# A change to a kernel

A Trainium2 kernel in raw Bass for eight cores. Each change is traced through the code before it is run; then its result is given, and at the end why.

## The inputs

From the reference program:

~~~python
kernel_name = 'mk_prb_d2_jaxref_1024_3c4736'
~~~

The reference program's inputs, by name, type and shape, before any split over the cores:

~~~text
L0_attn_x: float32 [8, 2048, 1024]
L0_attn_gamma: float32 [1024]
L0_attn_w_q: float32 [1024, 128]
L0_attn_w_kv: float32 [1024, 256]
L0_attn_w_out: float32 [128, 1024]
L0_ffn_Wr: float32 [1024, 8]
L0_ffn_br: float32 [8]
L0_ffn_W1: float32 [8, 1024, 4096]
L0_ffn_b1: float32 [8, 4096]
L0_ffn_W2: float32 [8, 4096, 1024]
L0_ffn_b2: float32 [8, 1024]
L1_attn_W_Q: float32 [32, 1024, 32]
L1_attn_W_K: float32 [32, 1024, 32]
L1_attn_W_V: float32 [2048, 1024, 1]
L1_attn_W_O: float32 [2048, 1, 1024]
L1_attn_b_Q: float32 [32, 32]
L1_attn_b_K: float32 [32, 32]
L1_attn_b_V: float32 [2048, 1]
L1_attn_virtual_k: float32 [16, 32, 32]
L1_attn_virtual_v: float32 [16, 2048, 1]
L1_ffn_W1: float32 [4096, 1024]
L1_ffn_b1: float32 [4096]
L1_ffn_W2: float32 [1024, 4096]
L1_ffn_b2: float32 [1024]
~~~

## The kernel

This version passes the check below. Parts that the changes do not touch are left out, as marked.

~~~python
import numpy as np
import ml_dtypes
from contextlib import ExitStack
import concourse.bass as bass
import concourse.mybir as mybir
from concourse.bass_utils import run_bass_kernel_spmd
F32 = mybir.dt.float32
BF16 = mybir.dt.bfloat16
I32 = mybir.dt.int32
U8 = mybir.dt.uint8
AX = mybir.AxisListType.X
OP = mybir.AluOpType
ACT = mybir.ActivationFunctionType
D = 1024
DT = 8
VKV = 16
# ... lines 17 to 20 left out
L1QSC = 32.0 ** -0.5
bfdt = ml_dtypes.bfloat16
SLOTS = 128
# ... lines 24 to 64 left out
CSHAPES = dict(ident32=(128, 128, F32), ident16=(128, 128, BF16),
# ... lines 66 to 72 left out
T = 2048
NT = T // 128
NCH = T // 512
def build():
# ... lines 77 to 89 left out
    wqf1 = dt("L1_WQ", [D, D], F32, kind="ExternalInput").ap()
    wkf1 = dt("L1_WK", [D, D], F32, kind="ExternalInput").ap()
# ... lines 92 to 96 left out
    vk1 = dt("L1_vk", [D, VKV], F32, kind="ExternalInput").ap()
    vv1_in = dt("L1_vv", [VKV, 2048], F32, kind="ExternalInput").ap()
# ... lines 99 to 105 left out
    sin_in = dt("c_sin", [128, T], F32, kind="ExternalInput").ap()
    cos_in = dt("c_cos", [128, T], F32, kind="ExternalInput").ap()
# ... lines 108 to 112 left out
    q_sc = dt("q_sc", [8, 128, T], BF16, kind="Internal").ap()
    k_sc = dt("k_sc", [8, 128, T + VKV], BF16, kind="Internal").ap()
    v_sc = dt("v_sc", [8, 128, NT + 1, 260], BF16, kind="Internal").ap()
# ... lines 116 to 121 left out
    def sbl(st, name, shape, ty, **kw):
        count[0] += 1
        return st.enter_context(nc.sbuf_tensor(f"{name}_{count[0]}", list(shape), ty, **kw))
    live_sems = []
    def sem(name):
        live_sems.append(nc.alloc_semaphore(name=name))
        return live_sems[-1]
# ... lines 129 to 133 left out
    xnT = sbl(st_xn, "xnT", (128, DT, T), BF16, side="right")
    acc = sbl(st_acc, "acc", (128, NT, D), F32, side="right")
    consts = {nm: sbl(es, "s_" + nm, (p_, f_), ty) for nm, (p_, f_, ty) in CSHAPES.items()}
# ... lines 137 to 142 left out
    bq_c = sbl(es, "bq_c", (128, 8), F32)
    bk_c = sbl(es, "bk_c", (128, 8), F32)
# ... lines 145 to 152 left out
    PS = [pA[:, 0:512], pA[:, 512:1024], pB[:, 0:512], pB[:, 512:1024],
          pC[:, 0:512], pC[:, 512:1024], pD[:, 0:512], pD[:, 512:1024]]
    PSB = [p.bitcast(BF16) for p in PS]
    ident32, ident16 = consts["ident32"], consts["ident16"]
    ones_row_bf, ones_row_f32 = consts["ones_row_bf"], consts["ones_row_f32"]
# ... lines 158 to 160 left out
        p_tr, v_ev, v_dr = sem("su_tr"), sem("su_ev"), sem("su_dr")
# ... lines 162 to 175 left out
                def _(sp):
                    for nm in CSHAPES:
                        sp.dma_start(out=consts[nm][:], in_=ci[nm]).then_inc(d_const, 16)
                    sp.wait_ge(v_z, 1)
                    nr = NTILE * SLOTS // 128
                    sp.dma_start(out=xs.rearrange("(p r) d -> p r d", p=128),
                                 in_=zrow[:].rearrange("p (o d) -> p o d", o=1).broadcast_to([128, nr, D])
                                 ).then_inc(d_z, 16)
                    sp.wait_ge(d_const, 16 * len(CSHAPES))
                    sp.wait_ge(d_z, 16)
                @block.gpsimd
                def _(pool):
                    pool.dma_start(out=graw[:], in_=g0).then_inc(d_par, 16)
                    pool.dma_start(out=wqf[:, :, 0:128],
                                   in_=wq0.rearrange("(a p) m -> p a m", p=128)).then_inc(d_par, 16)
                    pool.dma_start(out=wqf[:, :, 128:384],
                                   in_=wkv0.rearrange("(a p) m -> p a m", p=128)).then_inc(d_par, 16)
                    pool.dma_start(out=wrT[:], in_=wr0T.rearrange("e (a p) -> e a p", p=128)
                                   ).then_inc(d_par, 16)
                    pool.dma_start(out=bqrow[:, 0, :], in_=bq1).then_inc(d_par, 16)
                    pool.dma_start(out=bqrow[:, 1, :], in_=bk1).then_inc(d_par, 16)
                    pool.dma_start(out=b1frow[:], in_=b1_1).then_inc(d_par, 16)
                    pool.dma_start(out=br_b[:], in_=br0).then_inc(d_br, 16)
                    pool.wait_ge(d_br, 16)
                @block.tensor
                def _(pe):
                    pe.wait_ge(d_const, 16 * len(CSHAPES))
                    pe.wait_ge(d_par, 16 * 7)
                    for k, (src, dst, p_) in enumerate(todo):
                        if k >= 2:
                            pe.wait_ge(v_ev, k - 1)
                        pe.matmul(PS[k % 2][:, 0:p_], lhsT=src, rhs=ident32[0:p_, 0:p_],
                                  start=True, stop=True).then_inc(p_tr, 1)
                @block.vector
                def _(dve):
                    dve.memset(zrow[:], 0.0).then_inc(v_z, 1)
                    for k, (src, dst, p_) in enumerate(todo):
                        dve.wait_ge(p_tr, k + 1)
                        dve.tensor_copy(dst, PS[k % 2][:, 0:p_]).then_inc(v_ev, 1)
                    dve.wait_ge(d_par, 16 * 7)
                    dve.wait_ge(v_ev, len(todo))
                    for a in range(DT):
                        dve.tensor_scalar(out=wq_b[:, a, :], in0=wqf[:, a, 0:128],
                                          scalar1=gamma_c[:, a:a + 1], scalar2=QSC,
                                          op0=OP.mult, op1=OP.mult)
                        dve.tensor_scalar(out=wkv_b[:, a, :], in0=wqf[:, a, 128:384],
                                          scalar1=gamma_c[:, a:a + 1], scalar2=None, op0=OP.mult)
                    dve.tensor_copy(wr_b[:], wrtmp[:]).then_inc(v_dr, 1)
# ... lines 224 to 246 left out
                def _(sp):
                    for g in range(4):
                        sp.dma_start(out=acc[:, 4 * g:4 * g + 4, :], in_=srcv[:, 4 * g:4 * g + 4, :]
                                     ).then_inc(d_x[g], 16)
                    for i in range(NT):
                        if first:
                            sp.wait_ge(a_xn, i + 1)
                            sp.dma_start(out=xn_rows[i * 128:(i + 1) * 128, :], in_=xnb[:, i % 4, :]
                                         ).then_inc(d_st[i % 4], 16)
                        else:
                            sp.wait_ge(v_acc, i + 1)
                            sp.dma_start(out=o_out[i * 128:(i + 1) * 128, :], in_=acc[:, i, :]
                                         ).then_inc(d_st[i % 4], 16)
                    for j in range(4):
                        sp.wait_ge(d_st[j], 16 * NT // 4)
                if not first:
                    @block.gpsimd
                    def _(pool):
                        for i in range(NT):
                            if i >= 4:
                                pool.wait_ge(v_acc, i - 3)
                            pool.indirect_dma_start(
                                out=yg[:, i % 4, :], out_offset=None, in_=ys[:, :],
                                in_offset=bass.IndirectOffsetOnAxis(ap=slot_i[:, i:i + 1], axis=0)
                                ).then_inc(d_y[i % 4], 16)
# ... lines 272 to 365 left out
    def phase_l0_qkv(qT, kT, vT, S_full):
        p_q, v_q = sem("q_p"), sem("q_v")
        with nc.Block() as block:
            @block.tensor
            def _(pe):
                for c in range(NCH):
                    for wi in range(3):
                        g = c * 3 + wi
                        if g >= 4:
                            pe.wait_ge(v_q, g - 3)
                        for a in range(DT):
                            lhsT = wq_b[:, a, :] if wi == 0 else wkv_b[:, a, (wi - 1) * 128:wi * 128]
                            ins = pe.matmul(PS[g % 4], lhsT=lhsT, rhs=xnT[:, a, c * 512:(c + 1) * 512],
                                            start=(a == 0), stop=(a == DT - 1))
                        ins.then_inc(p_q, 1)
            @block.vector
            def _(dve):
                for c in range(NCH):
                    for wi in range(3):
                        g = c * 3 + wi
                        dve.wait_ge(p_q, g + 1)
                        dve.tensor_tensor(out=(qT, kT, vT)[wi][:, c * 512:(c + 1) * 512], in0=PS[g % 4],
                                          in1=S_full[:, c * 512:(c + 1) * 512],
                                          op=OP.mult).then_inc(v_q, 1)
    def phase_l0_state(qT, kT, vT, q_aug, q_tok, kvA, kvB, kvC):
        v_one, d_qa = sem("st_one"), sem("st_qa")
# ... lines 392 to 394 left out
        with ExitStack() as st:
# ... lines 396 to 401 left out
            with nc.Block() as block:
                @block.sync
                def _(sp):
                    for h in range(8):
                        sp.dma_start(out=q_aug[1:17, h, :], in_=qT[h * 16:(h + 1) * 16, :]
                                     ).then_inc(d_qa, 16)
                    sp.wait_ge(d_qa, 16 * 8)
                @block.vector
                def _(dve):
                    dve.memset(q_aug[0:1, :, :], 1.0)
                    dve.memset(k_tok[:, :, :, 0:1], 1.0)
                    dve.memset(v_tok[:, :, :, 0:1], 1.0).then_inc(v_one, 1)
# ... lines 414 to 423 left out
                    for i in range(NT):
# ... lines 425 to 430 left out
                        for j in range(16):
                            ins = dve.tensor_tensor(
                                out=kf2[:, i % 2, :, j * 16:(j + 1) * 16], in0=ksc[:],
                                in1=ksc[:, :, j:j + 1].broadcast_to([128, 8, 16]), op=OP.mult)
                        ins.then_inc(v_kf, 1)
                    for h in range(8):
                        for pi, (lo, hi, dst) in enumerate(parts):
                            g = h * 3 + pi
                            dve.wait_ge(p_kt, g + 1)
                            dve.tensor_copy(dst[:, h, :], PS[g % 2][0:(hi - lo), 0:17]).then_inc(v_kt, 1)
                @block.tensor
                def _(pe):
# ... lines 443 to 449 left out
                    pe.wait_ge(v_one, 1)
                    pe.wait_ge(v_tk, 3 * NT)
                    for i in range(NT):
                        pe.wait_ge(v_kf, i + 1)
                        for h in range(8):
                            pe.matmul(kvps[h][:, 0:17], lhsT=v_tok[:, i, h, :], rhs=k_tok[:, i, h, :],
                                      start=(i == 0), stop=False)
                            ins = pe.matmul(kvps[h][:, 17:273], lhsT=v_tok[:, i, h, :],
                                            rhs=kf2[:, i % 2, h, :], start=False, stop=(i == NT - 1))
                        ins.then_inc(p_kv, 1)
# ... lines 460 to 468 left out
                def _(act):
                    act.wait_ge(p_kv, NT)
                    for h in range(8):
                        act.copy(kvS[:, h, :], kvps[h]).then_inc(a_kv, 1)
    def phase_l0_out(q_aug, q_tok, kvA, kvB, kvC):
        d_wo, v_wz, v_qf, p_qt, v_qt = (sem("o_dwo"), sem("o_wz"), sem("o_vqf"), sem("o_pqt"), sem("o_vqt"))
        p_o, a_o, d_den = sem("o_po"), sem("o_ao"), [sem("o_dd0"), sem("o_dd1")]
        v_rc, p_b, v_sc, p_w, v_w = sem("o_rc"), sem("o_pb"), sem("o_sc"), sem("o_pw"), sem("o_vw")
        sel8 = consts["sel8"]
        with ExitStack() as st:
# ... lines 479 to 486 left out
            with nc.Block() as block:
                @block.gpsimd
                def _(pool):
                    pool.dma_start(out=wout2[1:17, :, :], in_=wo0.rearrange("(h e) m -> e h m", e=16),
                                   allow_slow_non_contiguous=True).then_inc(d_wo, 16)
                @block.sync
                def _(sp):
                    for g in range(8 * NCH):
                        sp.wait_ge(a_o, g + 1)
                        if g >= 8 and g % 8 == 0:
                            sp.wait_ge(v_rc, g // 8)
                        sp.dma_start(out=denL[g % 8:g % 8 + 1, :], in_=recS[0:1, g % 2, :]
                                     ).then_inc(d_den[g % 2], 16)
                @block.vector
                def _(dve):
                    dve.memset(wout2[0:1, :, :], 0.0).then_inc(v_wz, 1)
                    for c in range(NCH):
                        for jj in range(5):
                            if jj < 4:
# ... lines 506 to 513 left out
                                for j in range(16):
                                    ins = dve.tensor_tensor(
                                        out=qf2[:, jj % 2, :, j * 16:(j + 1) * 16], in0=qsc[:],
                                        in1=qsc[:, :, j:j + 1].broadcast_to([128, 8, 16]), op=OP.mult)
                                ins.then_inc(v_qf, 1)
# ... lines 519 to 535 left out
                        for h in range(8):
# ... lines 537 to 539 left out
                            dve.tensor_tensor(out=outS[:, h, :], in0=outS[:, h, :],
                                              in1=PS[4 + h % 2][0:17, :], op=OP.mult).then_inc(v_sc, 1)
                        for t in range(4):
                            for dch in range(2):
# ... lines 544 to 546 left out
                                dve.tensor_tensor(out=aslc, in0=aslc, in1=PS[6 + g % 2],
                                                  op=OP.add).then_inc(v_w, 1)
                @block.tensor
                def _(pe):
                    for c in range(NCH):
# ... lines 552 to 573 left out
                        for h in range(8):
                            g = 8 * c + h
                            if g >= 2:
                                pe.wait_ge(v_sc, g - 1)
                            pe.matmul(PS[4 + h % 2][0:17, :], lhsT=sel8[:, h * 17:(h + 1) * 17],
                                      rhs=recLb[:], start=True, stop=True).then_inc(p_b, 1)
                        pe.wait_ge(v_sc, 8 * (c + 1))
                        pe.wait_ge(d_wo, 16)
                        pe.wait_ge(v_wz, 1)
                        for t in range(4):
                            for dch in range(2):
# ... lines 585 to 587 left out
                                for h in range(8):
                                    ins = pe.matmul(PS[6 + g % 2], lhsT=outS[:, h, t * 128:(t + 1) * 128],
                                                    rhs=wout2[:, h, dch * 512:(dch + 1) * 512],
                                                    start=(h == 0), stop=(h == 7))
                                ins.then_inc(p_w, 1)
                @block.scalar
                def _(act):
                    for c in range(NCH):
                        for h in range(8):
                            g = 8 * c + h
                            act.wait_ge(p_o, g + 1)
                            if h == 0 and c >= 1:
                                act.wait_ge(p_w, 8 * c)
                            if g >= 2:
                                act.wait_ge(d_den[g % 2], 16 * (g // 2))
                            act.copy(outS[:, h, :], PS[2 + h % 2][0:17, :])
                            act.copy(recS[0:1, h % 2, :], PS[2 + h % 2][0:1, :]).then_inc(a_o, 1)
    def phase_route():
        d_rc, d_xr, d_sp = sem("r_dc"), sem("r_dxr"), sem("r_dsp")
        d_sc = [sem(f"r_dsc{j}") for j in range(4)]
        p_lg, v_df, a_ex, v_oh, p_rk, v_sl, v_tb = (sem("r_plg"), sem("r_vdf"), sem("r_aex"), sem("r_voh"),
                                                    sem("r_prk"), sem("r_vsl"), sem("r_vtb"))
        with ExitStack() as st:
# ... lines 611 to 635 left out
            with nc.Block() as block:
                @block.sync
                def _(sp):
                    for nm in RSHAPES:
                        sp.dma_start(out=rc[nm][:], in_=ci[nm]).then_inc(d_rc, 16)
                    sp.dma_start(out=xn_tok[:], in_=xn_rows.rearrange("(i p) d -> p i d", p=128)
                                 ).then_inc(d_xr, 16)
                    sp.dma_start(out=o_out.rearrange("(i p) d -> p i d", p=128), in_=acc[:]).then_inc(d_sp, 16)
                    sp.wait_ge(d_sp, 16)
                @block.tensor
                def _(pe):
                    for i in range(NT):
# ... lines 648 to 651 left out
                        ins = pe.matmul(psl, lhsT=ones_row_bf[:], rhs=br_b[:], start=False, stop=True)
                    ins.then_inc(p_lg, 1)
# ... lines 654 to 662 left out
                    for i in range(NT):
                        ins = pe.matmul(PS[2][:, 0:8], lhsT=rc["ones_sq_bf"][:], rhs=ohb[:, i, :],
                                        start=(i == 0), stop=(i == NT - 1))
                    ins.then_inc(p_rk, 1)
                @block.scalar
                def _(act):
                    act.wait_ge(v_df, 1)
                    act.activation(ex[:], df[:], ACT.Exp).then_inc(a_ex, 1)
                @block.vector
                def _(dve):
# ... lines 673 to 742 left out
                    dve.tensor_scalar(out=etab_i[0:1, 2, :], in0=et[0:1, 1:NTILE + 1], scalar1=16384.0, scalar2=None,
                                      op0=OP.mult).then_inc(v_tb, 1)
                @block.gpsimd
                def _(pool):
                    pool.wait_ge(d_xr, 16)
                    pool.wait_ge(v_sl, 1)
                    for i in range(NT):
                        if i >= 4:
                            pool.wait_ge(d_sc[i % 4], 16 * (i // 4))
                        pool.indirect_dma_start(
                            out=xs[:, :], out_offset=bass.IndirectOffsetOnAxis(ap=slot_i[:, i:i + 1], axis=0),
                            in_=xn_tok[:, i, :], in_offset=None).then_inc(d_sc[i % 4], 16)
                    for j in range(4):
                        pool.wait_ge(d_sc[j], 16 * NT // 4)
    def phase_moe():
# ... lines 758 to 764 left out
        with ExitStack() as st:
# ... lines 766 to 789 left out
            with nc.Block() as block:
# ... lines 791 to 856 left out
                def _(pe):
                    def turn(t):
# ... lines 859 to 863 left out
                        for a in range(DT):
                            ins = pe.transpose(PSB[3][:, a * 128:(a + 1) * 128],
                                               xr[:, t % 2, a * 128:(a + 1) * 128], ident16[:])
                        ins.then_inc(p_x, 1)
                    turn(0)
                    for u in range(8 * NTILE + 1):
                        if u < 8 * NTILE:
# ... lines 871 to 876 left out
                            for f in range(4):
                                for a in range(DT):
                                    ins = pe.matmul(PS[u % 3][:, f * SLOTS:(f + 1) * SLOTS],
                                                    lhsT=W1b[:, c, a, f * 128:(f + 1) * 128],
                                                    rhs=xsT[:, t % 2, a, :], start=(a == 0), stop=(a == DT - 1))
                            ins.then_inc(p_1, 1)
                        if u >= 1:
# ... lines 884 to 891 left out
                            for dch in range(2):
# ... lines 893 to 896 left out
                                for f in range(4):
                                    ins = pe.matmul(ps, lhsT=h[:, w % 3, f, :],
                                                    rhs=W2b[:, c, f, dch * 512:(dch + 1) * 512],
                                                    start=False, stop=(c == 7 and f == 3))
                                ins.then_inc(p_2, 1)
                            if c == 3 and t + 1 < NTILE:
                                turn(t + 1)
                            if t == 4 and c == 0:
                                pe.wait_ge(v_rd, 1)
                                pe.matmul(PS[3][:, 0:2], lhsT=consts["ones_sq_f32"][:], rhs=redc[:, 32:34],
                                          start=True, stop=True).then_inc(p_rd, 1)
                @block.scalar
                def _(act):
                    for u in range(8 * NTILE):
                        t, c = u // 8, u % 8
                        if c == 0:
                            act.wait_ge(d_b1[t % 2], 16 * (t // 2 + 1))
                        if u >= 3:
                            act.wait_ge(p_2, 2 * (u - 2))
                        act.wait_ge(p_1, u + 1)
                        for f in range(4):
                            ins = act.activation(h[:, u % 3, f, :], PS[u % 3][:, f * SLOTS:(f + 1) * SLOTS],
                                                 ACT.Relu, bias=b1t[:, t % 2, 4 * c + f:4 * c + f + 1])
                        ins.then_inc(a_1, 1)
                        if u < 32:
                            act.wait_ge(d_t[u % 2], 16 * (u // 2 + 1))
                            if u >= 1:
                                act.wait_ge(a_ab, u)
                            act.activation(ttmp[:], wbuf[:, u % 2, :], ACT.Abs,
                                           accum_out=redc[:, u:u + 1]).then_inc(a_ab, 1)
                @block.vector
                def _(dve):
                    def take(t):
# ... lines 930 to 932 left out
                        dve.tensor_copy(xsT[:, t % 2, :, :], PSB[3].rearrange("p (a s) -> p a s", a=DT)
                                        ).then_inc(v_x, 1)
                    take(0)
                    for t in range(NTILE):
                        if t == 4:
                            dve.wait_ge(a_ab, 32)
                            dve.tensor_reduce(redc[:, 32:33], redc[:, 0:16], AX, OP.add)
                            dve.tensor_reduce(redc[:, 33:34], redc[:, 16:32], AX, OP.add).then_inc(v_rd, 1)
                            dve.wait_ge(p_rd, 1)
                            dve.tensor_scalar(out=thr[:, :, 0], in0=PS[3][:, 0:2], scalar1=1.0 / float(1024 * 4096),
                                              scalar2=1e-8, op0=OP.mult, op1=OP.max)
                            dve.drain()
                            dve.tensor_scalar(out=thr[:, :, 0], in0=thr[:, :, 0], scalar1=0.5, scalar2=None,
                                              op0=OP.mult)
                            dve.drain()
                            dve.tensor_scalar(out=thr[:, :, 1], in0=thr[:, :, 0], scalar1=-1.0, scalar2=None,
                                              op0=OP.mult).then_inc(v_th, 1)
# ... lines 950 to 960 left out
                            dve.tensor_scalar(out=ttmp[:], in0=wbuf[:, u % 2, :], scalar1=thr[:, wi, 1:2],
                                              scalar2=None, op0=OP.is_lt)
                            if k >= 2:
                                dve.wait_ge(d_ts[k % 2], 16 * (k // 2))
                            dve.drain()
                            dve.scalar_tensor_tensor(out=tbuf[:, k % 2, :], in0=wbuf[:, u % 2, :],
                                                     scalar=thr[:, wi, 0:1], in1=ttmp[:], op0=OP.is_gt,
                                                     op1=OP.subtract).then_inc(v_tt, 1)
                        for k in range(2):
                            dve.wait_ge(p_2, 16 * t + 14 + k + 1)
                            if t >= 2 and k == 0:
# ... lines 972 to 1120 stand in the diff
        d_w1 = [sem(f"x_dw1{s}") for s in range(2)]
        d_wo = [sem(f"x_dwo{j}") for j in range(6)]
        d_den, d_o = [sem("x_dd0"), sem("x_dd1")], [sem("x_do0"), sem("x_do1")]
        v_sh, p_s, a_e, v_m, p_v = sem("x_vsh"), sem("x_ps"), sem("x_ae"), sem("x_vm"), sem("x_pv")
        v_zc, v_rc, p_rb, v_zn = sem("x_vzc"), sem("x_vrc"), sem("x_prb"), sem("x_vzn")
        p_1, a_1, p_o, v_o, p_wf = sem("x_p1"), sem("x_a1"), sem("x_po"), sem("x_vo"), sem("x_pwf")
        def units(c):
            full = [[(k, 128, 0, 0, 512, None)] for k in range(4 * c)]
            return full + [[(4 * c, 128, 0, 0, 512, 16)], [(4 * c + 1, 128, 0, 112, 400, 0)],
                           [(4 * c + 2, 128, 0, 240, 272, 0), (4 * c + 3, 128, 272, 368, 144, 0),
                            (4 * c + 4, VKV, 416, 496, 16, 0)]]
# ... lines 1132 to 1151 left out
        def piece(c, m):
            if c >= 1:
                if m < 32:
                    return "scale", m, 0, 1
# ... lines 1156 to 1159 left out
        with ExitStack() as st:
            kg = sbl(st, "kg", (128, 2, T + VKV), BF16)
# ... lines 1162 to 1166 left out
            w1p = sbl(st, "w1p", (128, 2, DT, 256), BF16)
            wout = sbl(st, "wout", (128, 48, 512), BF16)
            b2r1 = sbl(st, "b2r1", (1, D), BF16)
# ... lines 1170 to 1177 left out
            SC = [pA, pB]
            ZB = [pC[:, 0:512], pC[:, 512:1024]]
            FB = [pD[:, 0:512], pD[:, 512:1024]]
            with nc.Block() as block:
                @block.sync
                def _(sp):
                    def load_group(n):
                        c, a2 = n // 8, n % 8
                        b = n % 2
                        nk = 4 * c + 5
                        if n >= 2:
                            cp, gp = (n - 2) // 8, (n - 2) % 8
                            sp.wait_ge(p_v, 2 * (step_no(cp, 2 * gp + 1, 4 * cp + 2) + 1))
                        w = T + VKV if c == NCH - 1 else nk * 128
                        sp.dma_start(out=kg[:, b, 0:w], in_=k_sc[a2, :, 0:w]).then_inc(d_k[b], 16)
                        sp.dma_start(out=qg[:, b, :], in_=q_sc[a2, :, c * 512:(c + 1) * 512]).then_inc(d_q[b], 16)
                        sp.dma_start(out=vg[:, b, 0:nk, :], in_=v_sc[a2, :, 0:nk, :]).then_inc(d_v[b], 16)
# ... lines 1195 to 1197 left out
                    for n in range(32):
                        c, a2 = n // 8, n % 8
# ... lines 1200 to 1209 left out
                def _(pool):
# ... lines 1211 to 1228 left out
                    def store_out(c, g):
# ... lines 1230 to 1232 left out
                        pool.dma_start(out=o_out[r0:r0 + 128, (g // 4) * 512:(g // 4 + 1) * 512],
                                       in_=stg[:, n % 2, :], accum_op=OP.add).then_inc(d_o[n % 2], 16)
# ... lines 1235 to 1259 left out
                def _(pe):
                    def between_one(c, m):
# ... lines 1262 to 1271 left out
                        elif kind == "out":
# ... lines 1273 to 1280 left out
                            if i < 32:
                                ins = pe.matmul(FB[k % 2], lhsT=hbuf[:, i, qt * 128:(qt + 1) * 128],
                                                rhs=wout[:, i, :], start=(i == 0), stop=False)
                            elif i < 48:
                                ins = pe.matmul(FB[k % 2],
# ... lines 1286 to 1290 left out
                            if qt == 3 and i % 8 == 7 and i < 48:
                                ins.then_inc(p_wf, 1)
                        else:
# ... lines 1294 to 1300 left out
                            ins = pe.matmul(FB[k % 2], lhsT=w1p[:, (k // 2) % 2, i, (k % 2) * 128:(k % 2 + 1) * 128],
                                            rhs=xnT[:, i, c * 512:(c + 1) * 512], start=(i == 0), stop=(i == 7))
                            if i == 7:
                                ins.then_inc(p_1, 1)
                    def scores(s):
# ... lines 1306 to 1312 left out
                        for hh in range(2):
                            hb = 64 * (pair % 2) + 32 * hh
                            for k, rows, col, q0, nq, mk in units(c)[u]:
                                ins = pe.matmul(SC[s % 2][0:rows, hh * 512 + col:hh * 512 + col + nq],
# ... lines 1317 to 1319 left out
                            ins.then_inc(p_s, 1)
                    def values(s):
# ... lines 1322 to 1328 left out
                        for hh in range(2):
# ... lines 1330 to 1333 left out
                            for j, (k, rows, col, q0, nq, mk) in enumerate(segs):
                                ins = pe.matmul(ZB[hh][0:65, q0:q0 + nq],
# ... lines 1336 to 1338 left out
                            ins.then_inc(p_v, 1)
# ... lines 1340 to 1349 left out
                def _(act):
                    def gelu(c, k):
# ... lines 1352 to 1354 left out
                        act.activation(hbuf[:, k, :], FB[k % 2], ACT.Gelu, bias=b1c1[:, k:k + 1]).then_inc(a_1, 1)
                    act.wait_ge(v_sh, 1)
                    for s in range(NS):
# ... lines 1358 to 1360 left out
                        if s >= 2:
                            act.wait_ge(p_v, 2 * s - 2)
                        act.activation(expT[:, s % 2, :, 0:w], SC[s % 2].rearrange("p (h n) -> p h n", h=2)[:, :, 0:w],
                                       ACT.Exp, bias=shcol[:]).then_inc(a_e, 1)
# ... lines 1365 to 1375 left out
                def _(dve):
                    def take_values(c, pair):
                        for hh in range(2):
                            h = 2 * pair + hh
                            g = 32 * c + h
                            dve.wait_ge(p_v, 2 * step_no(c, pair, 4 * c + 2) + hh + 1)
# ... lines 1382 to 1395 left out
                    def take_between(c, m):
# ... lines 1397 to 1399 left out
                        if kind == "scale":
                            dve.wait_ge(p_rb, 32 * (c - 1) + k + 1)
                            z_ = zT[64 * (k % 2):64 * (k % 2) + 64, (c - 1) % 2, k // 2, :]
                            dve.tensor_tensor(out=z_, in0=z_, in1=FB[k % 2][0:64, :], op=OP.mult).then_inc(v_zn, 1)
# ... lines 1404 to 1411 left out
                    for s in range(NS):
# ... lines 1413 to 1416 left out
                        for k, rows, col, q0, nq, mk in segs:
                            e_ = expT[0:rows, s % 2, :, col:col + min(nq, 128 - mk)]
                            m_ = s_mask[0:rows, mk:min(mk + nq, 128)]
                            ins = dve.tensor_tensor(
                                out=e_, in0=e_, in1=m_.rearrange("p (o n) -> p o n", o=1)
                                .broadcast_to([rows, 2, min(nq, 128 - mk)]), op=OP.mult)
                        if segs:
                            ins.then_inc(v_m, 1)
# ... lines 1425 to 1430 left out
    with es:
        phase_setup()
        with ExitStack() as st_S:
            S_full = sbl(st_S, "S_full", (128, T), F32, side="right")
            phase_layernorm("n0", x_in, True, S_full)
            st_l0 = ExitStack()
            q_aug = sbl(st_l0, "q_aug", (17, 8, T), BF16)
# ... lines 1438 to 1441 left out
            st_qkv = ExitStack()
            qT = sbl(st_qkv, "qT", (128, T), BF16)
            kT = sbl(st_qkv, "kT", (128, T), BF16)
            vT = sbl(st_qkv, "vT", (128, T), BF16)
# ... lines 1446 to 1449 left out
            phase_l0_out(q_aug, q_tok, kvA, kvB, kvC)
        phase_route()
        st_acc.close()
        st_xn.close()
        st_w0.close()
        recycle_sems()
        phase_moe()
        recycle_sems()
        st_acc2, st_xn2 = ExitStack(), ExitStack()
        xnT = sbl(st_xn2, "xnT", (128, DT, T), BF16, side="right")
        acc = sbl(st_acc2, "acc", (128, NT, D), F32, side="right")
# ... lines 1461 to 1471 stand in the diff
    return nc
def flat(a):
    return np.ascontiguousarray(a, dtype=np.float32).reshape(-1)
def host_inputs(inputs, T=2048):
    f32 = np.float32
    c = host_constants(T)
    WQ = np.ascontiguousarray(
        inputs["L1_attn_W_Q"].reshape(8, 4, 1024, 32).transpose(2, 0, 1, 3).reshape(1024, 1024))
    WK = np.ascontiguousarray(
        inputs["L1_attn_W_K"].reshape(8, 4, 1024, 32).transpose(2, 0, 1, 3).reshape(1024, 1024))
    WV = np.ascontiguousarray(inputs["L1_attn_W_V"][:, :, 0].T)
# ... lines 1483 to 1489 left out
    base = {
# ... lines 1491 to 1494 left out
        "L0_WrT": np.ascontiguousarray(inputs["L0_ffn_Wr"].T, dtype=f32),
# ... lines 1496 to 1508 left out
        "c_sin": c["sin"][:, :T], "c_cos": c["cos"][:, :T],
# ... lines 1510 to 1521 left out
    for i in range(8):
        m = dict(base)
        m["x"] = np.ascontiguousarray(x[i, :T, :])
        in_maps.append(m)
    return in_maps
def kernel(**inputs):
    T = 2048
    nc = build()
    in_maps = host_inputs(inputs, T=T)
# ... lines 1531 to 1533 left out
~~~

## The check

Each version is built for the chip and then run in the instruction-level simulator with its race detector on. The run must end, and the outputs must be finite and agree with the reference within bounds. A version can fail by a data race, a semaphore race, a deadlock, NaN or inf, wrong values, a read of memory that it has not written, or a refusal by the build. The simulator fills memory that was never written with NaN and refuses most reads of bytes that still belong to an earlier tile.

## Change 1, to the kernel above

~~~diff
--- before.py
+++ after.py
@@ -972,149 +972,159 @@
                                 dve.wait_ge(d_y[t % 2], 16 * (t // 2))
                             dve.tensor_copy(yst[:, t % 2, k * 512:(k + 1) * 512], PS[4 + 2 * (t % 2) + k]
                                             ).then_inc(v_y, 1)
-    def phase_l1_qk(qrotT, krotT):
-        d_sc, d_w, d_vk, d_qk = sem("k_dsc"), sem("k_dw"), sem("k_dvk"), sem("k_dqk")
-        p_pq, v_ev, p_fl, v_ro = sem("k_pq"), sem("k_ev"), sem("k_fl"), sem("k_ro")
+    def phase_l1_qk(WVb, bv_r):
+        d_sc, d_wq, d_wk, d_vk, d_qk, d_vs = (sem("k_dsc"), sem("k_dwq"), sem("k_dwk"), sem("k_dvk"),
+                                            [sem(f"k_dqk{j}") for j in range(4)],
+                                            sem("k_dvs"))
+        d_bv, d_wv = sem("v_dbv"), [sem("v_dw0"), sem("v_dw1")]
+        v_bq, p_pq, a_ev, p_fl, v_ro = sem("k_vbq"), sem("k_pq"), sem("k_ev"), sem("k_fl"), sem("k_ro")
         items = [(w_, a2_, c_) for w_ in range(2) for a2_ in range(8) for c_ in range(NCH)]
         nit = len(items)
         with ExitStack() as st:
+            rotT = sbl(st, "rotT", (128, 4, T), BF16)
+            vkT = sbl(st, "vkT", (128, 8, VKV), BF16)
             sincos = sbl(st, "sincos", (128, 2, T), BF16)
-            Wb = sbl(st, "Wqk", (128, DT, D), BF16)
-            qb = sbl(st, "qb", (128, 2, 512), BF16)
-            rt1 = sbl(st, "rt1", (128, 512), BF16)
-            rt2 = sbl(st, "rt2", (128, 512), BF16)
-            with nc.Block() as block:
-                @block.gpsimd
-                def _(pool):
-                    pool.dma_start(out=sincos[:, 0, :], in_=sin_in).then_inc(d_sc, 16)
-                    pool.dma_start(out=sincos[:, 1, :], in_=cos_in).then_inc(d_sc, 16)
-                    pool.dma_start(out=Wb[:], in_=wqf1.rearrange("(a p) m -> p a m", p=128)).then_inc(d_w, 16)
-                    pool.dma_start(out=krotT[:, :, T:T + VKV], in_=vk1.rearrange("(a p) m -> p a m", p=128),
-                                   allow_slow_non_contiguous=True).then_inc(d_vk, 16)
-                    pool.wait_ge(p_pq, nit // 2)
-                    pool.wait_ge(d_w, 16)
-                    pool.dma_start(out=Wb[:], in_=wkf1.rearrange("(a p) m -> p a m", p=128)).then_inc(d_w, 16)
-                    pool.wait_ge(d_vk, 16)
-                @block.sync
-                def _(sp):
-                    for a2 in range(8):
-                        sp.wait_ge(v_ro, 4 * (a2 + 1))
-                        sp.dma_start(out=q_sc[a2, :, :], in_=qrotT[:, a2, :]).then_inc(d_qk, 16)
-                    sp.wait_ge(d_vk, 16)
-                    for a2 in range(8):
-                        sp.wait_ge(v_ro, 32 + 4 * (a2 + 1))
-                        sp.dma_start(out=k_sc[a2, :, :], in_=krotT[:, a2, :]).then_inc(d_qk, 16)
-                    sp.wait_ge(d_qk, 16 * 16)
-                @block.tensor
-                def _(pe):
-                    for p in range(nit + 1):
-                        if p < nit:
-                            which, a2, c = items[p]
-                            pe.wait_ge(d_w, 16 * (which + 1))
-                            if p >= 2:
-                                pe.wait_ge(v_ev, p - 1)
-                            for a in range(DT):
-                                ins = pe.matmul(PS[p % 2], lhsT=Wb[:, a, a2 * 128:(a2 + 1) * 128],
-                                                rhs=xnT[:, a, c * 512:(c + 1) * 512],
-                                                start=(a == 0), stop=(a == DT - 1))
-                            ins.then_inc(p_pq, 1)
-                        if p >= 1:
-                            pe.wait_ge(v_ev, p)
-                            if p >= 3:
-                                pe.wait_ge(v_ro, p - 2)
-                            pe.matmul(PS[2 + (p - 1) % 2], lhsT=consts["pflip"][:], rhs=qb[:, (p - 1) % 2, :],
-                                      start=True, stop=True).then_inc(p_fl, 1)
-                @block.vector
-                def _(dve):
-                    dve.wait_ge(d_sc, 32)
-                    for p in range(nit + 1):
-                        if p < nit:
-                            which, a2, c = items[p]
-                            dve.wait_ge(p_pq, p + 1)
-                            dve.drain()
-                            if which == 0:
-                                dve.tensor_scalar(out=qb[:, p % 2, :], in0=PS[p % 2],
-                                                  scalar1=bq_c[:, a2:a2 + 1], scalar2=L1QSC,
-                                                  op0=OP.add, op1=OP.mult).then_inc(v_ev, 1)
-                            else:
-                                dve.tensor_scalar(out=qb[:, p % 2, :], in0=PS[p % 2],
-                                                  scalar1=bk_c[:, a2:a2 + 1], scalar2=None,
-                                                  op0=OP.add).then_inc(v_ev, 1)
-                        if p >= 1:
-                            which, a2, c = items[p - 1]
-                            dve.wait_ge(p_fl, p)
-                            dve.drain()
-                            dve.tensor_tensor(out=rt1[:], in0=qb[:, (p - 1) % 2, :],
-                                              in1=sincos[:, 1, c * 512:(c + 1) * 512], op=OP.mult)
-                            dve.tensor_tensor(out=rt2[:], in0=PS[2 + (p - 1) % 2],
-                                              in1=sincos[:, 0, c * 512:(c + 1) * 512], op=OP.mult)
-                            dve.drain()
-                            dve.tensor_tensor(out=(qrotT if which == 0 else krotT)[:, a2, c * 512:(c + 1) * 512],
-                                              in0=rt1[:], in1=rt2[:], op=OP.add).then_inc(v_ro, 1)
-    def phase_l1_v(v_ext):
-        d_bv, d_vv, d_w, d_vs = sem("v_dbv"), sem("v_dvv"), sem("v_dw"), sem("v_dvs")
-        v_one, p_v, v_ev = sem("v_one"), sem("v_p"), sem("v_ev")
-        with ExitStack() as st:
-            WVb = sbl(st, "WVb", (128, DT, 1024), BF16)
-            bv_r = sbl(st, "bv_r", (1, 2048), BF16)
+            Wq = sbl(st, "Wq", (128, DT, D), BF16)
+            Wk = sbl(st, "Wk", (128, DT, D), BF16)
+            bqs = sbl(st, "bqs", (128, 8), F32)
+            qb = sbl(st, "qb", (128, 4, 512), BF16)
+            rt1 = sbl(st, "rt1", (128, 2, 512), BF16)
+            rt2 = sbl(st, "rt2", (128, 2, 512), BF16)
             wv_r = wvf1.rearrange("(a p) m -> p a m", p=128)
             with nc.Block() as block:
                 @block.gpsimd
                 def _(pool):
+                    pool.dma_start(out=Wq[:], in_=wqf1.rearrange("(a p) m -> p a m", p=128)).then_inc(d_wq, 16)
+                    pool.dma_start(out=sincos[:, 0, :], in_=sin_in).then_inc(d_sc, 16)
+                    pool.dma_start(out=sincos[:, 1, :], in_=cos_in).then_inc(d_sc, 16)
+                    pool.dma_start(out=Wk[:], in_=wkf1.rearrange("(a p) m -> p a m", p=128)).then_inc(d_wk, 16)
+                    pool.dma_start(out=vkT[:], in_=vk1.rearrange("(a p) m -> p a m", p=128),
+                                   allow_slow_non_contiguous=True).then_inc(d_vk, 16)
                     pool.dma_start(out=bv_r[:], in_=bv1).then_inc(d_bv, 16)
-                    pool.dma_start(out=WVb[:], in_=wv_r[:, :, 0:1024]).then_inc(d_w, 16)
-                    pool.wait_ge(v_one, 1)
-                    pool.dma_start(out=v_ext[0:VKV, NT, :, 0:64],
-                                   in_=vv1_in.rearrange("v (h r) -> v h r", h=32)).then_inc(d_vv, 16)
-                    pool.wait_ge(p_v, 2 * NT)
-                    pool.wait_ge(d_w, 16)
-                    pool.dma_start(out=WVb[:], in_=wv_r[:, :, 1024:2048]).then_inc(d_w, 16)
-                    pool.wait_ge(d_vv, 16)
+                    for half in range(2):
+                        pool.dma_start(out=WVb[:, half, :, :], in_=wv_r[:, :, half * 1024:(half + 1) * 1024]
+                                       ).then_inc(d_wv[half], 16)
+                    pool.wait_ge(d_vk, 16)
+                    pool.wait_ge(d_bv, 16)
+                    for half in range(2):
+                        pool.wait_ge(d_wv[half], 16)
                 @block.sync
                 def _(sp):
-                    for half in range(2):
-                        for kvt in range(NT):
-                            sp.wait_ge(v_ev, 2 * (half * NT + kvt) + 2)
-                            sp.dma_start(out=v_sc[4 * half:4 * half + 4, :, kvt, :].rearrange("g p m -> p g m"),
-                                         in_=v_ext[:, kvt, 16 * half:16 * half + 16, :]
-                                         .rearrange("p (g h) m -> p g (h m)", g=4)).then_inc(d_vs, 16)
-                    sp.wait_ge(d_vv, 16)
-                    sp.dma_start(out=v_sc[:, :, NT, :].rearrange("g p m -> p g m"),
-                                 in_=v_ext[:, NT, :, :].rearrange("p (g h) m -> p g (h m)", g=8)).then_inc(d_vs, 16)
-                    sp.wait_ge(d_vs, 16 * (2 * NT + 1))
+                    sp.wait_ge(d_vk, 16)
+                    sp.dma_start(out=k_sc[:, :, T:T + VKV].rearrange("g p m -> p g m"), in_=vkT[:],
+                                 allow_slow_non_contiguous=True).then_inc(d_vs, 16)
+                    for g in range(16):
+                        sp.wait_ge(v_ro, 4 * (g + 1))
+                        dst = q_sc[g, :, :] if g < 8 else k_sc[g - 8, :, 0:T]
+                        sp.dma_start(out=dst, in_=rotT[:, g % 4, :]).then_inc(d_qk[g % 4], 16)
+                    for j in range(4):
+                        sp.wait_ge(d_qk[j], 16 * 4)
+                    sp.wait_ge(d_vs, 16)
                 @block.tensor
                 def _(pe):
-                    pe.wait_ge(d_bv, 16)
-                    for half in range(2):
-                        pe.wait_ge(d_w, 16 * (half + 1))
-                        for kvt in range(NT):
-                            for hc2 in range(2):
-                                g = (half * NT + kvt) * 2 + hc2
-                                hc = half * 2 + hc2
-                                bk = 4 + g % 4
-                                if g >= 4:
-                                    pe.wait_ge(v_ev, g - 3)
-                                for a in range(DT):
-                                    pe.matmul(PS[bk], lhsT=xnT[:, a, kvt * 128:(kvt + 1) * 128],
-                                              rhs=WVb[:, a, hc2 * 512:(hc2 + 1) * 512],
-                                              start=(a == 0), stop=False)
-                                pe.matmul(PS[bk], lhsT=ones_row_bf[:], rhs=bv_r[0:1, hc * 512:(hc + 1) * 512],
-                                          start=False, stop=True).then_inc(p_v, 1)
+                    for p in range(nit + 2):
+                        if p < nit:
+                            which, a2, c = items[p]
+                            pe.wait_ge(d_wk if which else d_wq, 16)
+                            if p >= 4:
+                                pe.wait_ge(a_ev, p - 3)
+                            for a in range(DT):
+                                ins = pe.matmul(PS[p % 4], lhsT=(Wk if which else Wq)[:, a, a2 * 128:(a2 + 1) * 128],
+                                                rhs=xnT[:, a, c * 512:(c + 1) * 512],
+                                                start=(a == 0), stop=(a == DT - 1))
+                            ins.then_inc(p_pq, 1)
+                        if p >= 2:
+                            f = p - 2
+                            pe.wait_ge(a_ev, f + 1)
+                            if f >= 4:
+                                pe.wait_ge(v_ro, f - 3)
+                            pe.matmul(PS[4 + f % 4], lhsT=consts["pflip"][:], rhs=qb[:, f % 4, :],
+                                      start=True, stop=True).then_inc(p_fl, 1)
+                @block.scalar
+                def _(act):
+                    act.wait_ge(v_bq, 1)
+                    for p in range(nit):
+                        which, a2, c = items[p]
+                        act.wait_ge(p_pq, p + 1)
+                        if p >= 4:
+                            act.wait_ge(v_ro, p - 3)
+                        if which == 0:
+                            act.activation(qb[:, p % 4, :], PS[p % 4], ACT.Identity, bias=bqs[:, a2:a2 + 1],
+                                           scale=L1QSC).then_inc(a_ev, 1)
+                        else:
+                            act.activation(qb[:, p % 4, :], PS[p % 4], ACT.Identity,
+                                           bias=bk_c[:, a2:a2 + 1]).then_inc(a_ev, 1)
                 @block.vector
                 def _(dve):
-                    dve.memset(v_ext[:], 0.0)
-                    dve.drain()
-                    dve.memset(v_ext[:, :, :, 64:65], 1.0).then_inc(v_one, 1)
-                    dve.drain()
-                    for half in range(2):
-                        for kvt in range(NT):
-                            for hc2 in range(2):
-                                g = (half * NT + kvt) * 2 + hc2
-                                hc = half * 2 + hc2
-                                dve.wait_ge(p_v, g + 1)
-                                dve.tensor_copy(v_ext[:, kvt, hc * 8:(hc + 1) * 8, 0:64],
-                                                PS[4 + g % 4].rearrange("p (h r) -> p h r", h=8)
-                                                ).then_inc(v_ev, 1)
+                    dve.tensor_scalar(out=bqs[:], in0=bq_c[:], scalar1=L1QSC, scalar2=None,
+                                      op0=OP.mult).then_inc(v_bq, 1)
+                    dve.wait_ge(d_sc, 32)
+                    for p in range(nit):
+                        which, a2, c = items[p]
+                        g = 8 * which + a2
+                        dve.wait_ge(a_ev, p + 1)
+                        dve.tensor_tensor(out=rt1[:, p % 2, :], in0=qb[:, p % 4, :],
+                                          in1=sincos[:, 1, c * 512:(c + 1) * 512], op=OP.mult)
+                        dve.wait_ge(p_fl, p + 1)
+                        dve.tensor_tensor(out=rt2[:, p % 2, :], in0=PS[4 + p % 4],
+                                          in1=sincos[:, 0, c * 512:(c + 1) * 512], op=OP.mult)
+                        if c == 0 and g >= 4:
+                            dve.wait_ge(d_qk[g % 4], 16 * (g // 4))
+                        dve.drain()
+                        dve.tensor_tensor(out=rotT[:, g % 4, c * 512:(c + 1) * 512], in0=rt1[:, p % 2, :],
+                                          in1=rt2[:, p % 2, :], op=OP.add).then_inc(v_ro, 1)
+    def phase_l1_v(WVb, bv_r, v_ext):
+        d_vv, d_vs = sem("v_dvv"), sem("v_dvs")
+        v_one, p_v, v_ev = sem("v_one"), sem("v_p"), sem("v_ev")
+        with nc.Block() as block:
+            @block.gpsimd
+            def _(pool):
+                pool.wait_ge(v_one, 1)
+                pool.dma_start(out=v_ext[0:VKV, NT, :, 0:64],
+                               in_=vv1_in.rearrange("v (h r) -> v h r", h=32)).then_inc(d_vv, 16)
+                pool.wait_ge(d_vv, 16)
+            @block.sync
+            def _(sp):
+                for half in range(2):
+                    for kvt in range(NT):
+                        sp.wait_ge(v_ev, 2 * (half * NT + kvt) + 2)
+                        sp.dma_start(out=v_sc[4 * half:4 * half + 4, :, kvt, :].rearrange("g p m -> p g m"),
+                                     in_=v_ext[:, kvt, 16 * half:16 * half + 16, :]
+                                     .rearrange("p (g h) m -> p g (h m)", g=4)).then_inc(d_vs, 16)
+                sp.wait_ge(d_vv, 16)
+                sp.dma_start(out=v_sc[:, :, NT, :].rearrange("g p m -> p g m"),
+                             in_=v_ext[:, NT, :, :].rearrange("p (g h) m -> p g (h m)", g=8)).then_inc(d_vs, 16)
+                sp.wait_ge(d_vs, 16 * (2 * NT + 1))
+            @block.tensor
+            def _(pe):
+                for half in range(2):
+                    for kvt in range(NT):
+                        for hc2 in range(2):
+                            g = (half * NT + kvt) * 2 + hc2
+                            hc = half * 2 + hc2
+                            bk = 4 + g % 4
+                            if g >= 4:
+                                pe.wait_ge(v_ev, g - 3)
+                            for a in range(DT):
+                                pe.matmul(PS[bk], lhsT=xnT[:, a, kvt * 128:(kvt + 1) * 128],
+                                          rhs=WVb[:, half, a, hc2 * 512:(hc2 + 1) * 512],
+                                          start=(a == 0), stop=False)
+                            pe.matmul(PS[bk], lhsT=ones_row_bf[:], rhs=bv_r[0:1, hc * 512:(hc + 1) * 512],
+                                      start=False, stop=True).then_inc(p_v, 1)
+            @block.vector
+            def _(dve):
+                dve.memset(v_ext[:, NT, :, :], 0.0)
+                dve.drain()
+                dve.memset(v_ext[:, :, :, 64:65], 1.0).then_inc(v_one, 1)
+                for half in range(2):
+                    for kvt in range(NT):
+                        for hc2 in range(2):
+                            g = (half * NT + kvt) * 2 + hc2
+                            hc = half * 2 + hc2
+                            dve.wait_ge(p_v, g + 1)
+                            dve.tensor_copy(v_ext[:, kvt, hc * 8:(hc + 1) * 8, 0:64],
+                                            PS[4 + g % 4].rearrange("p (h r) -> p h r", h=8)
+                                            ).then_inc(v_ev, 1)
     def phase_l1_mix():
         d_k, d_q, d_v = [[sem(f"x_{n}{s}") for s in range(2)] for n in ("dk", "dq", "dv")]
         d_mk, d_sel, d_b2 = sem("x_dmk"), sem("x_dsel"), sem("x_db2")
@@ -1461,11 +1471,11 @@
         phase_layernorm("n1", o_out, False, None)
         st_acc2.close()
         with ExitStack() as st_l1:
-            qrotT = sbl(st_l1, "qrotT", (128, 8, T), BF16)
-            krotT = sbl(st_l1, "krotT", (128, 8, T + VKV), BF16)
+            WVb = sbl(st_l1, "WVb", (128, 2, DT, 1024), BF16)
+            bv_r = sbl(st_l1, "bv_r", (1, 2048), BF16)
+            phase_l1_qk(WVb, bv_r)
             v_ext = sbl(st_l1, "v_ext", (128, NT + 1, 32, 65), BF16)
-            phase_l1_qk(qrotT, krotT)
-            phase_l1_v(v_ext)
+            phase_l1_v(WVb, bv_r, v_ext)
         recycle_sems()
         phase_l1_mix()
         st_xn2.close()
~~~

### Trace

**Step 1. Hunks.**
- `phase_l1_qk` takes `WVb, bv_r`. Its semaphores become d_wq, d_wk, d_qk[4], d_vs, d_bv, d_wv[2], v_bq, a_ev and others.
- New buffers are rotT (4 slots), vkT, Wq, Wk, bqs, qb (4 slots), rt1 and rt2 (2 slots each).
- Pool loads everything, including both WV halves. SP stores vkT and 16 rotT groups.
- PE uses PS[0..3] for projections and PS[4..7] for flips. ACT now evacuates, and DVE rotates.
- `phase_l1_v` loses its weight loads and waits, its full memset of v_ext shrinks to slab NT, and one drain goes.
- The main body allocates WVb and bv_r, calls qk, then allocates v_ext.

**Step 2. Space.** In bytes per partition during qk: xnT 32768, WVb 32768, bv_r 4096, rotT 16384, vkT 256, sincos 8192, Wq and Wk 32768, bqs 32, qb 4096, rt1 and rt2 4096. That totals 135456. The old qk phase held xnT 32768, qrotT 32768, krotT 33024, v_ext 70720 and 28672 of temporaries, which is 197952. The new v phase holds 32768+36864+70720 = 140352. Both phases shrink beside the same constants.

**Step 3. Projection banks.** nit = 64. PE p=0..3 fills PS[0..3] freely. At p=4, `pe.wait_ge(a_ev, p - 3)` asks for 1, which is ACT's read of PS[0] at p=0. At p=63 it asks for 60, the read by ACT p=59, and 59%4 = 63%4 = 3. Each bank is reused only after its reader ends. Different engines may not touch one bank and quadrant at once. ACT reads only banks for which `act.wait_ge(p_pq, p + 1)` has passed.

**Step 4. Flip banks.** f = p-2 runs from 0 to 63. `pe.wait_ge(a_ev, f + 1)` makes qb[f%4] ready. For f=4, `v_ro >= 1` follows DVE's add for p=0. Is the earlier rt2 read of PS[4] also finished? A `dve.drain()` stands between the rt2 op and the add that increments v_ro, so it is. For f=63 the wait is 60, DVE p=59, the same bank 7.

**Step 5. qb reuse.** ACT p=4 overwrites qb[0] after `v_ro >= 1`. The DVE read for p=0 precedes that increment. PE also reads qb[0] in flip 0. DVE passed `wait_ge(p_fl, 1)` before its add, so v_ro=1 implies flip 0 is complete. For p=63: v_ro 60, flip 59, slot 3.

**Step 6. Could the three engines lock?** PE iteration 2 needs a_ev 1, ACT p=0 needs p_pq 1 and v_bq, and v_bq is DVE's first instruction. ACT p=10 needs v_ro 7 from DVE p=6. That needs p_fl 7, from flip 6 at PE iteration 8, ahead of PE's projection 10. PE iteration 8 needs a_ev 5, then a_ev 7 and v_ro 3, all older work. Iterations 64 and 65 only flip 62 and 63, needing a_ev 63 and 64, which ACT reaches from projections already issued. No cycle.

**Step 7. rotT ring.** Group g = 8*which+a2. SP's store g waits `v_ro >= 4*(g + 1)`: 4 for g=0, 64 for g=15. DVE before group 4 waits d_qk[0] >= 16, and before group 15 waits d_qk[3] >= 48, met by groups 3, 7 and 11. Could two DMAs in flight on one semaphore fill that count early? Store g+4 cannot be issued before DVE finishes group g+4, and DVE starts writing that group only after store g's full 16. One store per semaphore is in flight, so the count is exact. SP's first wait, d_vk, comes from an unblocked Pool DMA. At the end each d_qk reaches 64.

**Step 8. rt1/rt2.** Trip p writes slot p%2, whose last reader is the add of trip p-2. The drain in trip p-1 follows that add. The drain in trip p lies between writes and add. The drain before the qb read is gone, but ACT now writes qb, and `dve.wait_ge(a_ev, p + 1)` covers it.

**Step 9. Arithmetic and operands.** Old Q: (x + bq)*L1QSC. New: Identity(L1QSC*x + bqs) with bqs = bq*L1QSC. The Trainium skill's ScalarE page gives out = func(scale*in + bias), with per-partition bias allowed, so the values agree apart from rounding. K adds bk_c. bqs is written by DVE, and ACT waits v_bq. The flip's lhsT, cos/sin slots and columns are unchanged. PSUM inputs per DVE op: one. Casting loads stay on Pool, and SP copies bf16 to bf16.

**Step 10. vk columns.** vkT [128,8,16] is loaded from vk1 tiled as before. SP waits d_vk and stores to k_sc[:, :, T:T+16] as p g m, also [128,8,16]. K groups write columns 0:T only, disjoint from these. `sp.wait_ge(d_vs, 16)` ends it. Every k_sc byte the mix reads is written.

**Step 11. Removed weight waits in the v phase.** Who orders WVb and bv_r before PE's reads? Pool waits d_bv 16 and both d_wv 16 in the qk block before that block ends. Setup does the same with `pool.wait_ge(d_br, 16)` for br_b, read blocks later in route by PE without a wait, so block exit carries the order. PE reads WVb[:, half, a, hc2*512...] and bias slice hc*512, with hc = 2*half+hc2, matching the load of columns half*1024.

**Step 12. v_ext aliasing.** v_ext may take bytes of rotT, Wq or Wk. All rotT stores are waited by SP, vkT's by d_vs, sincos by DVE, and Wq/Wk by PE. WVb and bv_r sit on the outer stack and stay live. No in-flight transfer touches the reused bytes.

**Step 13. v_ext without the full memset.** For kvt < NT, copies hc=0..3 write heads 0..31, columns 0:64, all 128 partitions; column 64 comes from the second memset. Slab NT is zeroed, drained, then column 64 set. Store half=0, kvt=0 needs v_ev 2: hc 0 and 1, heads 0..15, exactly what it reads. Last store: half=1, kvt=15 needs 64.

**Step 14. Removed drain after the column memset.** Does v_ev 2 cover column 64? Later copies write other bytes, so no DVE hazard arises. The store's order rests on the memset finishing before a later DVE op's increment. VectorE is a strict FIFO, and the printed l0 state phase rests on the same property: three memsets with only the last counted by v_one, then PE reads. The long PE wait before the first copy adds distance. Pool's vv load waits v_one, which follows the drained slab memset, and SP's final store waits d_vv and comes after v_ev 64.

**Step 15. Semaphores.** qk allocates 17 and v 5, against 15 in all before. The recycle and layernorm lines are left out, but an addition of 7 is small against the 256 on the core, of which some are reserved, and names such as k_dvs and v_dvs do not clash.

**Step 16. Weighing.** No fault follows from the printed lines. The riskiest new access is SP's read of column 64 of v_ext without its own wait, closed by `sp.wait_ge(v_ev, 2 * (half * NT + kvt) + 2)` behind in-order DVE work. Next is WVb read by PE across the block boundary, closed by `pool.wait_ge(d_wv[half], 16)`. The forecast is a pass.

Verdict before the run: it passes the check (chance of passing: 88 in 100).

### Result

The version passed the check. It also gave the right result on a Trainium2 chip.

## Why change 1 passed

A near version failed with a semaphore race:

~~~text
SemaphoreRace: DVE (I-17237) waits for semaphore $129 k_dqk >= 16, which can be met by SP (I-16083) (incremented it to 16) and also by SP (I-16089) (incremented it to 64): on hardware the wait may pass after either.
~~~

From that version to this one:

~~~diff
--- before.py
+++ after.py
@@ -974,5 +974,6 @@
                                             ).then_inc(v_y, 1)
     def phase_l1_qk(WVb, bv_r):
-        d_sc, d_wq, d_wk, d_vk, d_qk, d_vs = (sem("k_dsc"), sem("k_dwq"), sem("k_dwk"), sem("k_dvk"), sem("k_dqk"),
+        d_sc, d_wq, d_wk, d_vk, d_qk, d_vs = (sem("k_dsc"), sem("k_dwq"), sem("k_dwk"), sem("k_dvk"),
+                                            [sem(f"k_dqk{j}") for j in range(4)],
                                             sem("k_dvs"))
         d_bv, d_wv = sem("v_dbv"), [sem("v_dw0"), sem("v_dw1")]
@@ -1016,6 +1017,7 @@
                         sp.wait_ge(v_ro, 4 * (g + 1))
                         dst = q_sc[g, :, :] if g < 8 else k_sc[g - 8, :, 0:T]
-                        sp.dma_start(out=dst, in_=rotT[:, g % 4, :]).then_inc(d_qk, 16)
-                    sp.wait_ge(d_qk, 16 * 16)
+                        sp.dma_start(out=dst, in_=rotT[:, g % 4, :]).then_inc(d_qk[g % 4], 16)
+                    for j in range(4):
+                        sp.wait_ge(d_qk[j], 16 * 4)
                     sp.wait_ge(d_vs, 16)
                 @block.tensor
@@ -1068,5 +1070,5 @@
                                           in1=sincos[:, 0, c * 512:(c + 1) * 512], op=OP.mult)
                         if c == 0 and g >= 4:
-                            dve.wait_ge(d_qk, 16 * (g - 3))
+                            dve.wait_ge(d_qk[g % 4], 16 * (g // 4))
                         dve.drain()
                         dve.tensor_tensor(out=rotT[:, g % 4, c * 512:(c + 1) * 512], in0=rt1[:, p % 2, :],
~~~

The easiest place to break was the new rotT ring. The old code kept all of qrotT and krotT and waited on d_qk only at the total, `16 * 16`, so store order did not matter. Now DVE rewrites rotT[:, g % 4] while SP stores of the other three slots may be in flight.

In the near version all stores raised one d_qk, and before group 4 DVE waited for `16 * (g - 3)` = 16. Stores 0 to 3 need only v_ro 4, 8, 12 and 16, so all may be in flight by then. The message shows this: the wait for 16 can be met by the SP increment to 16 and also by the one to 64. The Trainium skill's DMA page says completion is not FIFO per issuing engine and asks for one semaphore per in-flight slot. Sixteen could therefore be reached with other stores' increments from some DMA engines while store 0 still reads slot 0 on another.

Here `then_inc(d_qk[g % 4], 16)` and `dve.wait_ge(d_qk[g % 4], 16 * (g // 4))` keep the count exact. Store g+4 needs v_ro from a group that DVE starts writing only after store g's full 16, so each semaphore has one store in flight. At group 15 the wait for 48 counts stores 3, 7 and 11.

The trace in hindsight. Step 7 decided it: "One store per semaphore is in flight, so the count is exact." Its values recount correctly: 16 at group 4, 48 at group 15, 64 at the end. The byte sums of step 2 and the 17, 5 and 15 semaphores of step 15 also recount.

Step 11's "without a wait" for br_b rests on left-out lines of the route PE block, and step 15's room for semaphores on left-out allocations. Step 14's "adds distance" is a guess. Step 16 ranked column 64 above the ring, where the near version actually failed.

The pass of the check, build and simulator together, settles the space, semaphore supply and block-exit order for the checker. The correct chip run supports them but does not prove every order.

To carry over. When full-size buffers become a ring drained by DMAs, check that every increment which a slot's reuse wait does not count is ordered after the wait or after the increments that it counts, as one semaphore per slot with one store in flight on it ensures here; a running total over several outstanding stores, unless it counts them all, does not name the one that finished.
